# A change to a kernel

A Trainium2 kernel in raw Bass. Each change is traced through the code before it is run; then its result is given, and at the end why.

## The inputs

From the reference program:

~~~python
kernel_name = 'mk_metaformer_d4_conv_nchw256_r4_2789e0'
~~~

The reference program's inputs, by name, type and shape:

~~~text
x: float32 [4, 64, 16, 16]
L0_conv_W: float32 [64, 64]
L0_conv_b: float32 [64]
L0_ffn_Wr: float32 [64, 8]
L0_ffn_br: float32 [8]
L0_ffn_W1: float32 [8, 64, 128]
L0_ffn_b1: float32 [8, 128]
L0_ffn_W2: float32 [8, 128, 64]
L0_ffn_b2: float32 [8, 64]
L0_ffn_gamma: float32 [64]
L0_ffn_beta: float32 [64]
L1_conv_w1: float32 [64, 64, 1, 1]
L1_conv_b1: float32 [64]
L1_conv_w3: float32 [64, 64, 3, 3]
L1_conv_b3: float32 [64]
L1_conv_w5: float32 [64, 64, 5, 5]
L1_conv_b5: float32 [64]
L1_conv_wq: float32 [32, 64, 1, 1]
L1_conv_bq: float32 [32]
L1_conv_wk: float32 [32, 64, 1, 1]
L1_conv_bk: float32 [32]
L1_conv_wv: float32 [64, 64, 1, 1]
L1_conv_bv: float32 [64]
L1_conv_sigma: float32 []
L1_conv_ca_w1: float32 [4, 64, 1, 1]
L1_conv_ca_w2: float32 [64, 4, 1, 1]
L1_conv_sa_w: float32 [1, 2, 7, 7]
L1_conv_tail_w: float32 [64, 128, 1, 1]
L1_conv_tail_b: float32 [64]
L1_ffn_Wg: float32 [64, 8]
L1_ffn_bg: float32 [8]
L1_ffn_W1: float32 [8, 64, 256]
L1_ffn_b1: float32 [8, 256]
L1_ffn_W2: float32 [8, 256, 64]
L1_ffn_b2: float32 [8, 64]
L2_conv_conv_w: float32 [64, 256]
L2_conv_gamma: float32 [64]
L2_conv_beta: float32 [64]
L2_ffn_gate_w: float32 [64, 8]
L2_ffn_gate_b: float32 [8]
L2_ffn_W1: float32 [8, 64, 128]
L2_ffn_b1: float32 [8, 128]
L2_ffn_W2: float32 [8, 128, 64]
L2_ffn_b2: float32 [8, 64]
L3_conv_Wk: float32 [64, 64]
L3_conv_bk: float32 [64]
L3_conv_Wq: float32 [64, 64]
L3_conv_bq: float32 [64]
L3_conv_Wv: float32 [64, 64]
L3_conv_bv: float32 [64]
L3_conv_Wr: float32 [64, 64]
L3_conv_br: float32 [64]
L3_conv_w_dw: float32 [64, 2]
L3_ffn_gate_w: float32 [64, 8]
L3_ffn_gate_b: float32 [8]
L3_ffn_W1: float32 [8, 64, 128]
L3_ffn_b1: float32 [8, 128]
L3_ffn_W2: float32 [8, 128, 64]
L3_ffn_b2: float32 [8, 64]
~~~

## The kernel

This version passes the check below. Parts that the changes do not touch are left out, as marked.

~~~python
import math
import numpy as np
import concourse.bass as bass
from concourse import mybir
from contextlib import ExitStack
BATCH, CH, SIDE = 4, 64, 16
PIX = SIDE * SIDE
HALVES, INNER = 2, BATCH // 2
PART = HALVES * CH
COLS = INNER * PIX
TILES = COLS // 128
EXPERTS, TOP_K = 8, 2
HIDDEN = [128, 256, 128, 128]
# ... lines 14 to 33 left out
        at, spans[pack] = 0, {}
# ... lines 35 to 39 left out
def metaformer(nc, a):
    F32, F16, BF16 = mybir.dt.float32, mybir.dt.float16, mybir.dt.bfloat16
    ALU, ACT, AX = mybir.AluOpType, mybir.ActivationFunctionType, mybir.AxisListType.X
    mm, tr = nc.tensor.matmul, nc.tensor.transpose
    act = nc.scalar.activation
    V, G = nc.vector, nc.gpsimd
    SPANS, WIDTHS = pack_plan()
    with ExitStack() as ctx:
        def sb(name, shape, dt=F32):
            return ctx.enter_context(nc.sbuf_tensor(name, shape, dt))
        def sem(name):
            return ctx.enter_context(nc.semaphore(name))
        both = [ctx.enter_context(nc.psum_tensor(f"banks{2 * i}{2 * i + 1}", [128, 1024], F32)) for i in range(2)]
        bank = [both[i // 2][:, (i % 2) * 512:(i % 2 + 1) * 512] for i in range(4)]
# ... lines 54 to 57 left out
        w1_hi = [sb(f"w1_hi{l}", [128, EXPERTS * HIDDEN[l]], F16) for l in range(4)]
        w1_lo = [sb(f"w1_lo{l}", [128, EXPERTS * HIDDEN[l]], F16) for l in range(4)]
        w2 = [sb(f"w2_{l}", [128, EXPERTS * CH * HIDDEN[l] // 128]) for l in range(4)]
# ... lines 61 to 71 left out
        squares = sb("squares", [PART, COLS])
        log_var = sb("log_var", [PART, COLS])
        rstd = sb("rstd", [PART, COLS])
        normed = 3 * [sb(f"normed{k}", [PART, COLS]) for k in range(3)]
        x = [x_in] + (3 * [sb(f"x{k}", [PART, COLS]) for k in range(3)])[:8]
# ... lines 77 to 83 stand in the diff
            o, w = SPANS[p][name]
            return pack[p][:, o:o + w]
        def chunk(t, j):
            return t[:, j * PIX:(j + 1) * PIX]
        def tile(t, i):
            return t[:, i * 128:(i + 1) * 128]
        names = """act_chain ao_ps att_exp att_in att_ps attn bn_ab bn_out bn_ps bn_rstd bn_stats bn_var borders_zero c_tok
            ca_cl ca_e ca_h ca_in ca_r ca_s cbam_done conv_done conv_loaded conv_out conv_split ctx_ps
            ctx_sb dist dve_chain e_key e_lev field_bias final_ps first_loaded gated_c gauss_loaded haar
# ... lines 93 to 104 stand in the diff
        def _(sp):
            sp.dma_start(x_in[:, :], a["x"]).then_inc(S["x_loaded"], 16)
            sp.dma_start(pack["l0"][:, :], a["pack_l0"]).then_inc(S["l0_loaded"], 16)
            sp.dma_start(stage[0][:, :], a["w1_0"]).then_inc(S["w1_loaded0"], 16)
            sp.dma_start(w2[0][:, :], a["w2_0"]).then_inc(S["w2_loaded0"], 16)
# ... lines 110 to 112 left out
            sp.dma_start(stage[1][:, :], a["w1_1"]).then_inc(S["w1_loaded1"], 16)
            sp.dma_start(w2[1][:, :], a["w2_1"]).then_inc(S["w2_loaded1"], 16)
            sp.dma_start(toeplitz[:, :], a["toeplitz"]).then_inc(S["toeplitz_loaded"], 16)
            sp.dma_start(pack["l2"][:, :], a["pack_l2"]).then_inc(S["l2_loaded"], 16)
            sp.dma_start(gauss[:, :], a["gauss"]).then_inc(S["gauss_loaded"], 16)
            for l in (2, 3):
                sp.dma_start(stage[l][:, :], a[f"w1_{l}"]).then_inc(S[f"w1_loaded{l}"], 16)
                sp.dma_start(w2[l][:, :], a[f"w2_{l}"]).then_inc(S[f"w2_loaded{l}"], 16)
            sp.dma_start(pack["l3"][:, :], a["pack_l3"]).then_inc(S["l3_loaded"], 16)
            for j in range(INNER):
                sp.wait_ge(S["x_ready"], 2 * 8 + j + 1 - 2)
                sp.dma_start(a["out"][:, j * PIX:(j + 1) * PIX], chunk(x[8], j)).then_inc(S["out_stored"], 16)
            sp.wait_ge(S["out_stored"], 32)
        mixer = [sb(f"mixer{i}", [128, COLS]) for i in range(6)]
        rs2, qnorm, lognorm, rnorm, unit, t_rows = mixer
        O, QK, gated, cbam, ao_n, nonlocal_ = mixer
        upsampled, bn_in, bn_relu = mixer[0:3]
        ekey, query, qtok = mixer[0], mixer[1], mixer[2:6]
        usum = sb("usum", [128, INNER])
        usum_wide = sb("usum_wide", [128, INNER * 128])
# ... lines 133 to 139 stand in the diff
        x1_beta = sb("x1_beta", [PART, COLS])
        rt = {n: sb(f"rt_{n}", [128, 64]) for n in "logit shifted exp eq r oh1 rest oh2 mask picked weight rem rem2".split()}
        rs_ = {n: sb(f"rts_{n}", [128, 8]) for n in "peak i1 peak2 i2 sum inv".split()}
        parts = sb("parts", [128, TILES * 48], BF16)
        rows = sb("rows", [48, COLS], BF16)
        conv_b = sb("conv_b", [128, 1])
        neg_scale = sb("neg_scale", [128, 1])
# ... lines 147 to 149 left out
        L = [sb(f"L{h}", [96, COLS]) for h in range(2)]
        simil, attn = relu_sim, sq_sim
        v_rows = sb("v_rows", [128, 8 * 65])
# ... lines 153 to 163 left out
        bn = sb("bn", [128, 24])
        fbias = sb("fbias", [128, 8])
        peak = sb("peak", [128, 8])
        Z = sb("Z", [128, 8])
        iZ = sb("iZ", [128, 8])
# ... lines 169 to 174 stand in the diff
        mix_bd = sb("mix_bd", [128, 256])
        att = [sb(f"att{i}", [128, 6 * 64]) for i in range(4)]
        att_s = sb("att_s", [128, 24])
        att_sum = sb("att_sum", [128, 128])
        wr_scaled = sb("wr_scaled", [128, 64])
        bias_out = sb("bias_out", [128, 1])
        SETUP = 10
        NE = EXPERTS
# ... lines 183 to 188 left out
        def repeat(ap, n):
            return ap.unsqueeze(1).broadcast_to([ap.shape[0], n, ap.shape[1]])
        def g8(ap):
            return ap.rearrange("p (g e) -> p g e", e=8)
# ... lines 193 to 199 left out
            def link(self, ins):
                self.mark(ins)
                self.eng.wait_ge(self.sem, self.n)
        def x_count(k, j):
            return 2 * (k - 1) + j + 1
# ... lines 205 to 211 stand in the diff
                for j in range(INNER):
                    ready(j)
                    mm(bank[4 + j][:, 0:PIX], P("first", "center"), chunk(src, j), start=True, stop=True)\
                        .then_inc(S["ln_centered"], 1)
                for j in range(INNER):
                    pe.wait_ge(S["ln_squared"], 2 * k + j + 1)
                    mm(bank[6 + j][:, 0:PIX], P("first", "average"), chunk(squares, j), start=True, stop=True)\
                        .then_inc(S["ln_variance"], 1)
            def x_ready(k):
                return lambda j: pe.wait_ge(S["x_ready"], x_count(k, j))
            def experts(l, k):
                fc, base = fc_of[l], unit_base[l]
                if l:
                    pe.wait_ge(S["ln_out"], 2 * k + 2)
                    pe.wait_ge(S[f"l{l}_loaded"], 16)
                    for i in range(TILES):
                        last = mm(bank[7][:, i * 16:(i + 1) * 16], tile(normed[k], i), P(f"l{l}", "router"),
                                  start=True, stop=True)
                    last.then_inc(S["route_logits"], 1)
                pe.wait_ge(S["split_lo"], 4 * (l + 1))
                pe.wait_ge(S["split_hi"], 4 * (l + 1))
                pe.wait_ge(S[f"w1_split{l}"], 2)
                pe.wait_ge(S[f"w2_loaded{l}"], 16)
# ... lines 235 to 279 stand in the diff
            pe.wait_ge(S["ln_out"], 2)
            for i in range(TILES):
                last = mm(tile(bank[4], i), tile(normed[0], i), P("l0", "W"), start=True, stop=True)
            last.then_inc(S["l0_t"], 1)
            for j in range(INNER):
                pe.wait_ge(S["l0_xn"], j + 1)
                for h in range(HALVES):
                    for m in range(2):
                        at = j * PIX + m * 128
# ... lines 289 to 292 left out
            for j in range(INNER):
                pe.wait_ge(S["l0_simsq"], 2 * j + 2)
                for m in range(2):
                    for h in range(HALVES):
                        at = (2 * j + m) * 128 + 64 * h
# ... lines 298 to 301 left out
            norm(1, x[1], x_ready(1))
            pe.wait_ge(S["usum_ready"], 2)
            for j in range(INNER):
                last = mm(bank[7][:, 16 * j:16 * j + 16], usum_wide[:, j * 128:(j + 1) * 128], P("l0", "router"),
# ... lines 306 to 312 stand in the diff
            pe.wait_ge(S["v_hi"], 4)
            pe.wait_ge(S["v_lo"], 4)
            image = lambda ap: ap.rearrange("p (b y x) -> p b y x", b=INNER, x=SIDE)
            for t in range(TAPS):
                dy, dx = divmod(t, 5)
# ... lines 318 to 327 left out
            last.then_inc(S["qk_done"], 1)
            pe.wait_ge(S["ca_in"], 1)
            mm(bank[3][0:8, 0:4], P("l1", "ca1"), stats[:, :], start=True, stop=True).then_inc(S["ca_h"], 1)
            for i in range(TILES):
                last = mm(tile(bank[2], i), tile(O, i), P("l1", "wv"), start=True, stop=True)
            last.then_inc(S["v_rows_ps"], 1)
            pe.wait_ge(S["small_loaded"], 64)
            pe.wait_ge(S["ca_r"], 1)
            mm(bank[3][:, 0:2], ca2[0:8, :], ca_in[:, :], start=True, stop=True).then_inc(S["ca_s"], 1)
            def distances(j):
                for h in range(HALVES):
                    for m in range(2):
                        at = j * PIX + m * 128
# ... lines 341 to 343 left out
            pe.wait_ge(S["qk_lin"], 4)
            pe.wait_ge(S["qk_sq"], 4)
            pe.wait_ge(S["pool_setup"], SETUP)
# ... lines 347 to 349 left out
                last = tr(tile(bank[3], i % 2 * 2 + i // 2), tile(gated, i), P("l0", "identity"))
            last.then_inc(S["c_tok"], 1)
            distances(1)
            pe.wait_ge(S["toeplitz_loaded"], 16)
            pe.wait_ge(S["v_rows"], 1)
            pe.wait_ge(S["sa_in"], 2)
            feats = sa_feat[:, :].rearrange("p (c b n h) -> p c n b h", c=2, b=INNER, n=2)
            for c in range(2):
                for n in range(2):
                    at = 8 * c + 4 * n
                    last = mm(bank[2][0:4, 0:PIX], sa_feat[:, at:at + 4], toeplitz[:, (2 * c + n) * PIX:(2 * c + n + 1) * PIX],
                              start=c + n == 0, stop=c + n == 2)
            last.then_inc(S["sa_ps"], 1)
            pe.wait_ge(S["qk_sb"], 1)
            for j in range(INNER):
                pe.wait_ge(S["attn"], 2 * j + 2)
                for r in range(4):
                    for m in range(2):
                        for h in range(HALVES):
                            i = 2 * j + h
                            at = i * 512 + m * PIX + r
# ... lines 371 to 375 left out
                if j == 0:
                    pe.wait_ge(S["sa_map"], 1)
# ... lines 378 to 380 left out
                    last.then_inc(S["sa_bc"], 1)
            pe.wait_ge(S["cbam_done"], 1)
            for j in range(INNER):
                mm(bank[2 + j][:, 0:PIX], P("l1", "tail0"), chunk(cbam, j), start=True, stop=False)
                pe.wait_ge(S["nonlocal_in"], j + 1)
                mm(bank[2 + j][:, 0:PIX], P("l1", "tail1"), chunk(nonlocal_, j), start=False, stop=True)\
                    .then_inc(S["tail"], 1)
# ... lines 388 to 408 left out
                last = tr(tile(bank[3], i), tile(U, i), P("l0", "identity"))
# ... lines 410 to 413 left out
            last.then_inc(S["q_ps"], 1)
            pe.wait_ge(S["vtok"], 1)
# ... lines 416 to 422 left out
            last.then_inc(S["v3_ps"], 1)
            def to_tokens(b, src, n):
                for i in range(TILES):
                    last = tr(tile(bank[b], i), tile(src, i), P("l0", "identity"))
                last.then_inc(S["tok_ps"], 1)
# ... lines 428 to 433 left out
            pe.wait_ge(S["v3_rows"], 1)
# ... lines 435 to 438 left out
            pe.wait_ge(S["q_sb"], 1)
            for i in range(TILES):
                last = tr(tile(bank[1], i), tile(qtok[3], i), P("l0", "identity"))
            last.then_inc(S["qc_ps"], 1)
            pe.wait_ge(S["tok_a"], 2)
# ... lines 444 to 449 left out
            pe.wait_ge(S["tok_a"], 4)
            pe.wait_ge(S["tok_d"], 2)
# ... lines 452 to 463 left out
            pe.wait_ge(S["qc_sb"], 1)
# ... lines 465 to 471 left out
        def _(sc):
            sc.dma_start(pack["first"][:, :], a["pack_first"]).then_inc(S["first_loaded"], 16)
            nc.scalar.preload_act_table_set("natural_log_exp_and_others")
            st = Steps(sc, "act_chain")
            def norm(k):
                eps = P("first", "eps6" if LN_EPS[k] == 1e-6 else "eps5")
                for j in range(INNER):
                    sc.wait_ge(S["ln_centered"], 2 * k + j + 1)
                    act(chunk(squares, j), bank[4 + j][:, 0:PIX], ACT.Square).then_inc(S["ln_squared"], 1)
                marks = []
                for j in range(INNER):
                    sc.wait_ge(S["ln_variance"], 2 * k + j + 1)
                    marks.append(st.mark(act(chunk(log_var, j), bank[6 + j][:, 0:PIX], ACT.Ln, bias=eps)))
                for j in range(INNER):
# ... lines 486 to 497 stand in the diff
                    sc.wait_ge(S["moe_hidden"], base + u + 1)
                    if u >= 3:
# ... lines 500 to 509 stand in the diff
                act(chunk(rs2, j), chunk(log_var, j), ACT.Exp, scale=-1.0).then_inc(S["l0_rs2"], 1)
            for j in range(INNER):
                sc.wait_ge(S["l0_q"], j + 1)
                st.link(act(chunk(lognorm, j), chunk(qnorm, j), ACT.Ln, scale=float(CH)))
                act(chunk(rnorm, j), chunk(lognorm, j), ACT.Exp, scale=-0.5).then_inc(S["l0_rn"], 1)
            for i in range(BATCH):
                sc.wait_ge(S["l0_sim"], i + 1)
# ... lines 517 to 527 stand in the diff
                sc.wait_ge(S["ln_out"], 2 * 3 + j + 1)
                for h in range(HALVES):
                    act(pads[h][64 * h:64 * h + 64, j, 2:2 + SIDE, 2:2 + SIDE],
                        grid(chunk(normed[3], j)[64 * h:64 * h + 64, :]), ACT.Copy).then_inc(S["v_hi"], 1)
            sc.wait_ge(S["conv_done"], 1)
            sc.wait_ge(S["pool_setup"], SETUP)
# ... lines 534 to 536 left out
            sc.wait_ge(S["qk_sb"], 1)
            for h in range(HALVES):
                act(R[h][32:64, :], QK[64 * h:64 * h + 32, :], ACT.Square).then_inc(S["qk_sq"], 1)
                act(L[h][64:96, :], QK[64 * h + 32:64 * h + 64, :], ACT.Square).then_inc(S["qk_sq"], 1)
            sc.wait_ge(S["ca_cl"], 1)
            act(ca[:, 2:4], ca[:, 0:2], ACT.Exp, scale=-1.0).then_inc(S["ca_e"], 1)
            sc.wait_ge(S["neg_scale"], 1)
            for i in range(BATCH):
                sc.wait_ge(S["dist"], i + 1)
                cut = slice(i * 512, (i + 1) * 512)
                st.link(act(simil[:, cut], bank[4 + i][:, :], ACT.Exp, scale=neg_scale[:, 0:1]))
                act(attn[:, cut], simil[:, cut], ACT.Exp, bias=P("first", "minus_one")).then_inc(S["attn"], 1)
                if i == 2:
                    sc.wait_ge(S["sa_cl"], 1)
# ... lines 551 to 558 stand in the diff
            act(bn[:, 13:14], bn[:, 12:13], ACT.Exp, scale=-0.5).then_inc(S["bn_rstd"], 1)
            sc.wait_ge(S["bn_ab"], 2)
            for j in range(INNER):
                act(chunk(bn_relu, j), chunk(bn_in, j), ACT.Relu, bias=bn[:, 16:17], scale=bn[:, 14:15])\
# ... lines 563 to 570 stand in the diff
                act(chunk(ekey, j), chunk(bank[0], j), ACT.Exp, bias=fbias[:, j:j + 1], accum_out=Z[:, j:j + 1])\
                    .then_inc(S["e_key"], 1)
            for j in range(INNER):
                act(chunk(elev[0], j), chunk(normed[7], j), ACT.Exp, bias=fbias[:, 2 + 3 * j:3 + 3 * j],
                    accum_out=Z[:, 2 + 3 * j:3 + 3 * j]).then_inc(S["e_lev"], 1)
            for j in range(INNER):
                sc.wait_ge(S["field_bias"], 3 + j)
# ... lines 578 to 581 left out
            sc.wait_ge(S["q_in"], 1)
            act(qtok[2][:, :], qtok[1][:, :], ACT.Exp).then_inc(S["q_exp"], 1)
            for n, (b, name) in enumerate(((0, "ek"), (6, "e0"), (3, "e1"), (4, "e2"))):
                sc.wait_ge(S["tok_ps"], (1, 2, 5, 6)[n])
                act(tok[name][:, :], bank[b][:, :], ACT.Copy).then_inc(S["tok_a"], 1)
            sc.wait_ge(S["att_in"], 1)
# ... lines 588 to 595 stand in the diff
            TT, TS, STT = V.tensor_tensor, V.tensor_scalar, V.scalar_tensor_tensor
            def rmax(out, in_):
                return V.tensor_reduce(out, in_, AX, ALU.max)
            def rsum(out, in_):
                return V.tensor_reduce(out, in_, AX, ALU.add)
            def norm(k):
                for j in range(INNER):
                    ve.wait_ge(S["ln_rstd"], 2 * k + j + 1)
                    TT(chunk(normed[k], j), bank[4 + j][:, 0:PIX], chunk(rstd, j), ALU.mult).then_inc(S["ln_out"], 1)
            def split(k, l):
                for j in range(INNER):
                    for h in range(HALVES):
                        ve.wait_ge(S["split_hi"], 4 * l + 2 * j + h + 1)
                        here, other = slice(64 * h, 64 * h + 64), slice(64 - 64 * h, 128 - 64 * h)
                        TT(chunk(split_x[h], j)[other, :], chunk(normed[k], j)[here, :], chunk(split_x[h], j)[here, :],
                           ALU.subtract).then_inc(S["split_lo"], 1)
            def top2(logit, groups, rank):
# ... lines 613 to 619 left out
                st.link(TT(g8(c("oh1")), g8(c("r")), spread_to(s("i1"), 8), ALU.is_equal))
                st.link(STT(c("rest"), c("oh1"), -3e38, logit, ALU.mult, ALU.add))
                st.link(rmax(s("peak2"), g8(c("rest"))))
                st.link(TT(g8(c("eq")), g8(c("rest")), spread_to(s("peak2"), 8), ALU.is_equal))
                st.link(TT(c("r"), c("eq"), rank[:, 0:n], ALU.mult))
# ... lines 625 to 630 stand in the diff
                st.link(TT(g8(rt["logit"][:, :]), g8(bank[7][:, 0:64]), repeat(P(p, "router_b"), 8), ALU.add))
                st.link(rmax(rs_["peak"][:, :], g8(rt["logit"][:, :])))
                TT(g8(rt["shifted"][:, :]), g8(rt["logit"][:, :]), spread_to(rs_["peak"][:, :], 8), ALU.subtract)\
                    .then_inc(S["route_shift"], 1)
# ... lines 635 to 640 stand in the diff
                st.link(TT(g8(rt["weight"][:, :]), g8(rt["picked"][:, :]), spread_to(rs_["inv"][:, :], 8), ALU.mult))
                part = [parts[:, :].rearrange("p (g a e) -> p g a e", a=3, e=8)[:, :, n, :] for n in range(3)]
                st.link(V.tensor_copy(part[0], g8(rt["weight"][:, :])))
                st.link(TT(g8(rt["rem"][:, :]), g8(rt["weight"][:, :]), part[0], ALU.subtract))
                st.link(V.tensor_copy(part[1], g8(rt["rem"][:, :])))
                TT(part[2], g8(rt["rem"][:, :]), part[1], ALU.subtract).then_inc(S["route_parts"], 1)
# ... lines 647 to 670 stand in the diff
            TT(w1_lo[0][:, :], stage[0][:, :], w1_hi[0][:, :], ALU.subtract).then_inc(S["w1_split0"], 1)
            norm(0)
            for j in range(INNER):
                ve.wait_ge(S["l0_rs2"], j + 1)
                STT(chunk(qnorm, j), bank[6 + j][:, 0:PIX], 1e-16 / CH * LN_EPS[0], chunk(rs2, j), ALU.max, ALU.mult)\
# ... lines 676 to 678 left out
            TT(t_rows[:, :].rearrange("p (g c) -> p g c", c=64), bank[4][:, :].rearrange("p (g c) -> p g c", c=64),
               repeat(P("l0", "b_row"), 8), ALU.add).then_inc(S["l0_t_rows"], 1)
            for j in range(INNER):
                ve.wait_ge(S["l0_rn"], j + 1)
                ve.wait_ge(S["ln_out"], j + 1)
                TT(chunk(unit, j), chunk(normed[0], j), chunk(rnorm, j), ALU.mult).then_inc(S["l0_xn"], 1)
# ... lines 685 to 688 left out
            for j in range(INNER):
                ve.wait_ge(S["l0_mixed"], j + 1)
                TT(chunk(x[1], j), bank[5 + j][:, 0:PIX], chunk(x[0], j), ALU.add).then_inc(S["x_ready"], 1)
            for j in range(INNER):
# ... lines 693 to 696 left out
                V.tensor_copy(usum_wide[:, j * 128:(j + 1) * 128], usum[:, j:j + 1].broadcast_to([128, 128]))\
                    .then_inc(S["usum_ready"], 1)
            split(1, 0)
            ve.wait_ge(S["route_logits0"], 1)
            s4 = lambda name: l0_small[name][:, 0:4]
            c4 = lambda name: g8(l0[name][:, :])
            st.link(STT(c4("logit"), g8(bank[7][:, 0:32]), 1.0 / PIX, repeat(P("l0", "router_b"), 4), ALU.mult, ALU.add))
# ... lines 704 to 709 stand in the diff
            st.link(rsum(l0_small["load"][:, :], l0["prob"][:, :].rearrange("p (g e) -> p e g", e=8)))
            st.link(TS(l0_small["load"][:, :], l0_small["load"][:, :], float(PIX), 1e-30, ALU.mult, ALU.max))
            st.link(V.reciprocal(l0_small["scale"][:, :], l0_small["load"][:, :]))
            capacity = float(math.ceil(BATCH * PIX * 1.25 / NE))
            st.link(TS(l0_small["scale"][:, :], l0_small["scale"][:, :], capacity, 1.0, ALU.mult, ALU.min))
            st.link(TT(c4("scaled"), c4("prob"), repeat(l0_small["scale"][:, :], 4), ALU.mult))
# ... lines 716 to 721 stand in the diff
            st.link(rmax(s4("peak3"), c4("prob2")))
# ... lines 723 to 728 stand in the diff
            by_half = l0["picked"][:, :].rearrange("p (b h e) -> p b h e", b=INNER, h=2)
            inv_half = s4("inv3").rearrange("p (b h) -> p b h", h=2)
# ... lines 731 to 746 stand in the diff
            for j in range(INNER):
                ve.wait_ge(S["ln_out"], 2 * 2 + j + 1)
                STT(chunk(x[2], j), chunk(normed[2], j), P("l0", "gamma"), chunk(x1_beta, j), ALU.mult, ALU.add)\
                    .then_inc(S["x_ready"], 1)
            norm(3)
            ve.wait_ge(S["borders_zero"], 2)
            for j in range(INNER):
                for h in range(HALVES):
                    ve.wait_ge(S["v_hi"], 2 * j + h + 1)
                    here, other = slice(64 * h, 64 * h + 64), slice(64 - 64 * h, 128 - 64 * h)
                    win = lambda rows_: pads[h][rows_, j, 2:2 + SIDE, 2:2 + SIDE]
                    TT(win(other), grid(chunk(normed[3], j)[here, :]), win(here), ALU.subtract).then_inc(S["v_lo"], 1)
            ve.wait_ge(S["l1_loaded"], 16)
            st.link(TS(neg_scale[:, :], P("l1", "sigma"), P("l1", "sigma"), -2.0, ALU.mult, ALU.mult))
            V.reciprocal(neg_scale[:, :], neg_scale[:, :]).then_inc(S["neg_scale"], 1)
# ... lines 762 to 764 left out
            ve.wait_ge(S["qk_done"], 1)
            TS(QK[:, :], bank[1][:, :], P("l1", "qk_b"), None, ALU.add).then_inc(S["qk_sb"], 1)
# ... lines 767 to 769 left out
            ve.wait_ge(S["qk_sb"], 1)
            for h in range(HALVES):
                V.tensor_copy(R[h][0:32, :], QK[64 * h:64 * h + 32, :]).then_inc(S["qk_lin"], 1)
                TS(L[h][0:32, :], QK[64 * h + 32:64 * h + 64, :], -2.0, None, ALU.mult).then_inc(S["qk_lin"], 1)
            ve.wait_ge(S["ca_s"], 1)
            TS(ca[:, 0:2], bank[3][:, 0:2], -80.0, None, ALU.max).then_inc(S["ca_cl"], 1)
            ve.wait_ge(S["v_rows_ps"], 1)
            TT(v_rows[:, :].rearrange("p (g c) -> p g c", c=65)[:, :, 0:64],
               bank[2][:, :].rearrange("p (g c) -> p g c", c=64), repeat(P("l1", "bv_row"), 8), ALU.add)\
                .then_inc(S["v_rows"], 1)
# ... lines 780 to 782 left out
            for j in range(INNER):
                TS(chunk(gated, j), chunk(O, j), ca[:, 6 + j:7 + j], None, ALU.mult).then_inc(S["gated_c"], 1)
            ve.wait_ge(S["c_tok"], 1)
            by_group = bank[3][:, :].rearrange("p (g c) -> p g c", c=64)
            rmax(sa_feat[:, 8:16], by_group).then_inc(S["sa_in"], 1)
            st.link(rsum(sa_feat[:, 0:8], by_group))
            TS(sa_feat[:, 0:8], sa_feat[:, 0:8], 1.0 / CH, None, ALU.mult).then_inc(S["sa_in"], 1)
            ve.wait_ge(S["sa_ps"], 1)
            TS(sa[:, 0:PIX], bank[2][0:4, 0:PIX], -80.0, None, ALU.max).then_inc(S["sa_cl"], 1)
            ve.wait_ge(S["sa_exp"], 1)
            st.link(TS(sa[:, 2 * PIX:3 * PIX], sa[:, PIX:2 * PIX], 1.0, None, ALU.add))
            V.reciprocal(sa[:, 3 * PIX:4 * PIX], sa[:, 2 * PIX:3 * PIX]).then_inc(S["sa_map"], 1)
            def normalise(j):
# ... lines 796 to 801 left out
                TT(chunk(nonlocal_, j), chunk(ao_n, j), chunk(O, j), ALU.add).then_inc(S["nonlocal_in"], 1)
            normalise(0)
            ve.wait_ge(S["sa_bc"], 1)
            TT(cbam[:, :], bank[3][:, :], gated[:, :], ALU.mult).then_inc(S["cbam_done"], 1)
            normalise(1)
            for j in range(INNER):
                ve.wait_ge(S["tail"], j + 1)
                STT(chunk(x[3], j), bank[2 + j][:, 0:PIX], P("l1", "tail_b"), chunk(x[2], j), ALU.add, ALU.add)\
                    .then_inc(S["x_ready"], 1)
# ... lines 811 to 904 left out
                V.tensor_copy(tok[name][:, :], bank[b][:, :]).then_inc(S["tok_d"], 1)
            ve.wait_ge(S["qc_ps"], 1)
            V.tensor_copy(query[:, :], bank[1][:, :]).then_inc(S["qc_sb"], 1)
# ... lines 908 to 939 left out
            for j in range(INNER):
                ve.wait_ge(S["final_ps"], j + 1)
                STT(chunk(x[7], j), bank[1 + j][:, 0:PIX], bias_out[:, 0:1], chunk(x[6], j), ALU.add, ALU.add)\
                    .then_inc(S["x_ready"], 1)
# ... lines 944 to 948 left out
        def _(po):
            po.dma_start(pack["l1"][:, :], a["pack_l1"]).then_inc(S["l1_loaded"], 16)
            po.dma_start(select[:, :], a["select"]).then_inc(S["small_loaded"], 16)
            po.dma_start(ident16[:, :], a["identity16"]).then_inc(S["small_loaded"], 16)
            po.dma_start(ca2[:, :], a["ca2"]).then_inc(S["small_loaded"], 16)
            po.dma_start(spread[:, :], a["spread"]).then_inc(S["small_loaded"], 16)
            setup = Steps(po, "pool_setup")
            for h in range(HALVES):
                G.memset(padded[h][:, :], 0.0).then_inc(S["borders_zero"], 1)
                po.wait_ge(S["borders_zero"], h + 1)
# ... lines 959 to 964 left out
            po.wait_ge(S["l1_loaded"], 16)
            G.tensor_tensor(sig2[:, :], P("l1", "cb1"), P("l1", "cb3"), ALU.add).then_inc(S["pool_chain"], 1)
            po.wait_ge(S["pool_chain"], 1)
            setup.link(G.tensor_tensor(conv_b[:, :], sig2[:, :], P("l1", "cb5"), ALU.add))
            po.wait_ge(S["conv_loaded"], 48)
            taps = conv5[:, :].rearrange("p (y x o) -> p y x o", y=5, x=5)
            t3 = conv3[:, :].rearrange("p (y x o) -> p y x o", y=3, x=3)
            for y in range(3):
                G.tensor_tensor(taps[:, 1 + y, 1:4, :], taps[:, 1 + y, 1:4, :], t3[:, y, :, :], ALU.add)\
                    .then_inc(S["pool_chain"], 1)
            po.wait_ge(S["pool_chain"], 4)
            G.tensor_tensor(taps[:, 2, 2, :], taps[:, 2, 2, :], conv1[:, :], ALU.add).then_inc(S["pool_chain"], 1)
            po.wait_ge(S["pool_chain"], 5)
            G.tensor_copy(conv_hi[:, :], conv5[:, :]).then_inc(S["conv_split"], 1)
            po.wait_ge(S["conv_split"], 1)
            G.tensor_tensor(conv_lo[:, :], conv5[:, :], conv_hi[:, :], ALU.subtract).then_inc(S["conv_split"], 1)
            po.wait_ge(S["l0_loaded"], 16)
            po.wait_ge(S["x_ready"], 2)
            G.tensor_scalar(x1_beta[:, :], x[1][:, :], P("l0", "beta"), None, ALU.add).then_inc(S["l0_x1b"], 1)
            def split_weights(l):
                po.wait_ge(S[f"w1_loaded{l}"], 16)
                G.tensor_copy(w1_hi[l][:, :], stage[l][:, :]).then_inc(S[f"w1_split{l}"], 1)
                po.wait_ge(S[f"w1_split{l}"], 1)
                G.tensor_tensor(w1_lo[l][:, :], stage[l][:, :], w1_hi[l][:, :], ALU.subtract)\
                    .then_inc(S[f"w1_split{l}"], 1)
            for l in (1, 2, 3):
                split_weights(l)
            po.wait_ge(S["l3_loaded"], 16)
# ... lines 993 to 1004 stand in the diff
def _stacked_rows(m):
    return np.concatenate([m, m], axis=0)
def _both_halves(m):
    r, c = m.shape
# ... lines 1009 to 1016 left out
def _gauss_levels():
# ... lines 1018 to 1035 left out
    both = np.concatenate([m.T for m in maps], axis=1).astype(np.float32)
    return both.reshape(2, 128, 2 * PIX).transpose(1, 0, 2).reshape(128, -1)
def kernel(**inputs):
# ... lines 1039 to 1055 left out
    tail = v["L1_conv_tail_w"][:, :, 0, 0]
# ... lines 1057 to 1077 left out
    for l in range(4):
# ... lines 1079 to 1083 left out
        w2 = v[f"L{l}_ffn_W2"].reshape(EXPERTS, f // 128, 128, 64)
# ... lines 1085 to 1105 left out
    wide = np.zeros((2, 31, 31), np.float32)
    wide[:, 12:19, 12:19] = v["L1_conv_sa_w"][0]
    at = np.arange(SIDE)[:, None] - np.arange(SIDE)[None, :] + 15
# ... lines 1109 to 1121 left out
~~~

## The check

Each version is built for the chip and then run in the instruction-level simulator with its race detector on. The run must end, and the outputs must be finite and agree with the reference within bounds. A version can fail by a data race, a semaphore race, a deadlock, NaN or inf, wrong values, a read of memory that it has not written, or a refusal by the build. The simulator fills memory that was never written with NaN and refuses most reads of bytes that still belong to an earlier tile.

## Change 1, to the kernel above

~~~diff
--- before.py
+++ after.py
@@ -77,7 +77,9 @@
         split_x = [sb(f"split_x{h}", [128, COLS], F16) for h in range(HALVES)]
         padded = [sb(f"padded{h}", [128, INNER * PAD_SIDE * PAD_SIDE], F16) for h in range(HALVES)]
         hidden = [sb(f"hidden{i}", [128, 2 * COLS]) for i in range(3)]
-        weight_rows = sb("weight_rows", [PART, 2 * COLS])
+        last_wide = sb("last_wide", [PART, COLS])
+        term_odd = sb("term_odd", [PART, COLS])
+        total_odd = sb("total_odd", [PART, COLS])
         term = [sb(f"term{i}", [PART, COLS]) for i in range(2)]
         total = sb("total", [PART, COLS])
         def P(p, name):
@@ -93,12 +95,12 @@
             k_ps l0_exp l0_exp_in l0_loaded l0_mixed l0_q l0_relu l0_rn l0_rs2 l0_sim l0_simsq l0_t
             l0_t_rows l0_term l0_x1b l0_xn l1_loaded l2_loaded l3_loaded lap_ps lap_sb ln_centered ln_out
             ln_rstd ln_squared ln_variance mix_ps mix_w moe_gelu moe_hidden moe_term moe_total moe_wide
-            moe_wide_sb moe_y neg_scale nonlocal_in out_stored pool_chain pool_setup q_exp q_in q_ps q_sb
-            qc_ps qc_sb qk_done qk_lin qk_sb qk_sq route_exp route_logits route_logits0 route_parts
-            route_rows route_shift route_transposed sa_bc sa_cl sa_exp sa_in sa_map sa_ps small_loaded
-            split_hi split_lo tail toeplitz_loaded tok_a tok_d tok_ps usum_ready v3_ps v3_rows v_hi v_lo
-            v_rows v_rows_ps vtok vtok_ps w0_ps x_loaded x_ready z_ps w1_loaded0 w1_loaded1 w1_loaded2
-            w1_loaded3 w2_loaded0 w2_loaded1 w2_loaded2 w2_loaded3 w1_split0 w1_split1 w1_split2 w1_split3""".split()
+            moe_y moe_y_sb neg_scale nonlocal_in out_stored pool_chain pool_setup q_exp q_in q_ps q_sb qc_ps
+            qc_sb qk_done qk_lin qk_sb qk_sq route_exp route_logits route_logits0 route_parts route_rows
+            route_shift route_transposed sa_bc sa_cl sa_exp sa_in sa_map sa_ps small_loaded split_hi
+            split_lo tail toeplitz_loaded tok_a tok_d tok_ps usum_ready v3_ps v3_rows v_hi v_lo v_rows
+            v_rows_ps vtok vtok_ps w0_ps x_loaded x_ready z_ps w1_loaded0 w1_loaded1 w1_loaded2 w1_loaded3
+            w2_loaded0 w2_loaded1 w2_loaded2 w2_loaded3 w1_split0 w1_split1 w1_split2 w1_split3""".split()
         S = {n: sem(n) for n in names}
         block = ctx.enter_context(nc.Block())
         @block.sync
@@ -133,7 +135,6 @@
         l0 = {n: sb(f"l0_{n}", [128, 32]) for n in "logit shifted prob scaled shifted2 prob2 shifted3 exp3 picked".split()}
         l0_small = {n: sb(f"l0s_{n}", [128, 8]) for n in "peak sum inv load scale peak2 sum2 inv2 peak3 sum3 inv3".split()}
         l0_weight = sb("l0_weight", [128, INNER * EXPERTS])
-        l0_b2w = sb("l0_b2w", [128, INNER * EXPERTS])
         l0_b2s = sb("l0_b2s", [128, INNER])
         relu_sim = sb("relu_sim", [128, BATCH * 512])
         sq_sim = sb("sq_sim", [128, BATCH * 512])
@@ -169,6 +170,7 @@
         spare = [buf[:, i * COLS:(i + 1) * COLS] for buf in hidden for i in range(2)]
         elev, lap = spare[0:3], spare[3:5]
         spare = [buf[:, i * COLS:(i + 1) * COLS] for buf in (relu_sim, sq_sim) for i in range(4)]
+        y_sb = spare
         tok = dict(zip("v l1 l2 ek e0 e1 e2 value".split(), spare))
         qs = sb("qs", [128, 24])
         ctx_bd = sb("ctx_bd", [128, 256])
@@ -205,7 +207,7 @@
         fc_of = [h // 128 for h in HIDDEN]
         unit_base = [sum(NE * fc_of[i] for i in range(l)) for l in range(4)]
         LN_FFN = [1, 4, 6, 8]
-        LN_MIX = [0, 3, 5, 7]
+        TRANSPOSE_AT = 4
         @block.tensor
         def _(pe):
             def norm(k, src, ready):
@@ -235,45 +237,46 @@
                 units = NE * fc
                 def wide(e):
                     if e >= 2:
-                        pe.wait_ge(S["moe_wide_sb"], NE * (l - 1) + e - 1)
+                        pe.wait_ge(S["moe_term"], NE * (l - 1) + e - 1)
                     mm(bank[6 + e % 2][:, :], select[0:48, e * 128:(e + 1) * 128], rows[0:48, :],
                        start=True, stop=True).then_inc(S["moe_wide"], 1)
-                for u in range(units + 1):
-                    if u < units:
-                        e, f = divmod(u, fc)
-                        if u >= 2:
-                            pe.wait_ge(S["moe_gelu"], base + u - 1)
-                        at = e * HIDDEN[l] + f * 128
-                        for h in range(HALVES):
-                            out = both[u % 2][:, h * 512:(h + 1) * 512]
-                            mm(out, w1_hi[l][:, at:at + 128], split_x[h][:, :], start=True, stop=False)
-                            last = mm(out, w1_lo[l][:, at:at + 128], split_x[h][:, :], start=False, stop=True)
-                        last.then_inc(S["moe_hidden"], 1)
-                    if l and u == 3:
+                def down(v):
+                    e, f = divmod(v, fc)
+                    pe.wait_ge(S["moe_gelu"], base + v + 1)
+                    if f == 0 and e >= 2:
+                        pe.wait_ge(S["moe_y_sb"], (NE - 1) * l + e - 1)
+                    for h in range(HALVES):
+                        last = mm(bank[4 + e % 2][64 * h:64 * h + 64, :],
+                                  w2[l][:, (f * NE + e) * CH:(f * NE + e + 1) * CH],
+                                  hidden[v % 3][:, h * 512:(h + 1) * 512], start=f == 0, stop=f == fc - 1)
+                    last.then_inc(S["moe_y"], 1)
+                for u in range(units):
+                    e, f = divmod(u, fc)
+                    if u >= 2:
+                        pe.wait_ge(S["moe_gelu"], base + u - 1)
+                    at = e * HIDDEN[l] + f * 128
+                    for h in range(HALVES):
+                        out = both[u % 2][:, h * 512:(h + 1) * 512]
+                        mm(out, w1_hi[l][:, at:at + 128], split_x[h][:, :], start=True, stop=False)
+                        last = mm(out, w1_lo[l][:, at:at + 128], split_x[h][:, :], start=False, stop=True)
+                    last.then_inc(S["moe_hidden"], 1)
+                    if u:
+                        down(u - 1)
+                    if l and u == TRANSPOSE_AT:
                         pe.wait_ge(S["route_parts"], l)
                         for i in range(TILES):
                             last = tr(bank[7][0:48, :].bitcast(BF16)[:, i * 128:(i + 1) * 128],
                                       parts[:, i * 48:(i + 1) * 48], ident16[:, :])
                         last.then_inc(S["route_transposed"], 1)
-                        pe.wait_ge(S["route_rows"], l)
-                        wide(0)
-                        wide(1)
-                    if u >= 1:
-                        v = u - 1
-                        e, f = divmod(v, fc)
-                        pe.wait_ge(S["moe_gelu"], base + v + 1)
-                        if f == 0 and e >= 2:
-                            if l:
-                                pe.wait_ge(S["moe_term"], (NE - 1) * (l - 1) + e - 1)
-                            else:
-                                pe.wait_ge(S["l0_term"], 2 * (e - 1))
-                        for h in range(HALVES):
-                            last = mm(bank[4 + e % 2][64 * h:64 * h + 64, :],
-                                      w2[l][:, (f * NE + e) * CH:(f * NE + e + 1) * CH],
-                                      hidden[v % 3][:, h * 512:(h + 1) * 512], start=f == 0, stop=f == fc - 1)
-                        last.then_inc(S["moe_y"], 1)
-                        if l and f == fc - 1 and e >= 2:
-                            wide(e)
+                    if l and u > TRANSPOSE_AT and 2 * (u - TRANSPOSE_AT - 1) < NE:
+                        if u == TRANSPOSE_AT + 1:
+                            pe.wait_ge(S["route_rows"], l)
+                        wide(2 * (u - TRANSPOSE_AT - 1))
+                        wide(2 * (u - TRANSPOSE_AT - 1) + 1)
+                if l and units - 1 - TRANSPOSE_AT < NE // 2:
+                    for e in range(2 * (units - 1 - TRANSPOSE_AT), NE):
+                        wide(e)
+                down(units - 1)
             pe.wait_ge(S["first_loaded"], 16)
             norm(0, x[0], lambda j: pe.wait_ge(S["x_loaded"], 16))
             pe.wait_ge(S["l0_loaded"], 16)
@@ -306,7 +309,7 @@
                           start=True, stop=True)
             last.then_inc(S["route_logits0"], 1)
             experts(0, 1)
-            norm(2, total, lambda j: pe.wait_ge(S["l0_term"], 14 + j + 1))
+            norm(2, total, lambda j: pe.wait_ge(S["l0_term"], 16 + j + 1))
             norm(3, x[2], x_ready(2))
             pe.wait_ge(S["conv_split"], 2)
             pe.wait_ge(S["borders_zero"], 2)
@@ -486,12 +489,15 @@
                     sc.wait_ge(st.sem, marks[j])
                     act(chunk(rstd, j), chunk(log_var, j), ACT.Exp, scale=-0.5).then_inc(S["ln_rstd"], 1)
             def split(k, l):
+                nc.scalar.preload_act_table_set("gelu_and_others")
                 for j in range(INNER):
                     sc.wait_ge(S["ln_out"], 2 * k + j + 1)
                     for h in range(HALVES):
                         act(chunk(split_x[h], j)[64 * h:64 * h + 64, :], chunk(normed[k], j)[64 * h:64 * h + 64, :],
                             ACT.Copy).then_inc(S["split_hi"], 1)
-            def experts(l):
+            def tanh_half(out, in_):
+                return act(out, in_, ACT.Tanh, scale=0.5)
+            def experts(l, between):
                 fc, base = fc_of[l], unit_base[l]
                 for u in range(NE * fc):
                     e, f = divmod(u, fc)
@@ -500,10 +506,19 @@
                         sc.wait_ge(S["moe_y"], base + u - 2)
                     act(hidden[u % 3][:, :], both[u % 2][:, :], ACT.Gelu,
                         bias=P(f"l{l}", "e_b1")[:, e * fc + f:e * fc + f + 1]).then_inc(S["moe_gelu"], 1)
+                    between(u)
+                    if u and u % fc == 0:
+                        e = u // fc - 1
+                        sc.wait_ge(S["moe_y"], base + u)
+                        act(y_sb[e], bank[4 + e % 2][:, :], ACT.Identity, bias=P(f"l{l}", "e_b2")[:, e:e + 1])\
+                            .then_inc(S["moe_y_sb"], 1)
                 nc.scalar.preload_act_table_set("natural_log_exp_and_others")
             def route_exp(l):
-                sc.wait_ge(S["route_shift"], l)
-                act(rt["exp"][:, :], rt["shifted"][:, :], ACT.Exp).then_inc(S["route_exp"], 1)
+                def step(u):
+                    if u == 0:
+                        sc.wait_ge(S["route_shift"], l)
+                        tanh_half(rt["exp"][:, :], rt["shifted"][:, :]).then_inc(S["route_exp"], 1)
+                return step
             sc.wait_ge(S["first_loaded"], 16)
             norm(0)
             for j in range(INNER):
@@ -517,11 +532,12 @@
                 act(relu_sim[:, i * 512:(i + 1) * 512], bank[i][:, :], ACT.Relu).then_inc(S["l0_relu"], 1)
             norm(1)
             split(1, 0)
-            for n in range(3):
-                sc.wait_ge(S["l0_exp_in"], n + 1)
-                a_in, a_out = (("shifted", "prob"), ("shifted2", "prob2"), ("shifted3", "exp3"))[n]
-                act(l0[a_out][:, :], l0[a_in][:, :], ACT.Exp).then_inc(S["l0_exp"], 1)
-            experts(0)
+            def image_routing(u):
+                if u < 3:
+                    sc.wait_ge(S["l0_exp_in"], u + 1)
+                    a_in, a_out = (("shifted", "prob"), ("shifted2", "prob2"), ("shifted3", "exp3"))[u]
+                    tanh_half(l0[a_out][:, :], l0[a_in][:, :]).then_inc(S["l0_exp"], 1)
+            experts(0, image_routing)
             norm(2)
             norm(3)
             for j in range(INNER):
@@ -551,8 +567,7 @@
                     act(sa[:, PIX:2 * PIX], sa[:, 0:PIX], ACT.Exp, scale=-1.0).then_inc(S["sa_exp"], 1)
             norm(4)
             split(4, 1)
-            route_exp(1)
-            experts(1)
+            experts(1, route_exp(1))
             norm(5)
             sc.wait_ge(S["bn_var"], 1)
             st.link(act(bn[:, 12:13], bn[:, 11:12], ACT.Ln, bias=P("first", "eps5")))
@@ -563,8 +578,7 @@
                     .then_inc(S["bn_out"], 1)
             norm(6)
             split(6, 2)
-            route_exp(2)
-            experts(2)
+            experts(2, route_exp(2))
             norm(7)
             for j in range(INNER):
                 sc.wait_ge(S["field_bias"], 2)
@@ -588,8 +602,7 @@
             act(att[2][:, :], att[1][:, :], ACT.Exp).then_inc(S["att_exp"], 1)
             norm(8)
             split(8, 3)
-            route_exp(3)
-            experts(3)
+            experts(3, route_exp(3))
         @block.vector
         def _(ve):
             st = Steps(ve, "dve_chain")
@@ -625,6 +638,10 @@
                 st.link(rmax(s("i2"), g8(c("r"))))
                 st.link(TT(g8(c("oh2")), g8(c("r")), spread_to(s("i2"), 8), ALU.is_equal))
                 st.link(TT(c("mask"), c("oh1"), c("oh2"), ALU.add))
+            def exp_of(t, n):
+                st.link(TS(rt["rem"][:, 0:n], t, -1.0, 1.0, ALU.mult, ALU.add))
+                st.link(V.reciprocal(rt["rem2"][:, 0:n], rt["rem"][:, 0:n]))
+                st.link(STT(t, t, 1.0, rt["rem2"][:, 0:n], ALU.add, ALU.mult))
             def route(l):
                 p = f"l{l}"
                 ve.wait_ge(S["route_logits"], l)
@@ -635,6 +652,7 @@
                 ve.wait_ge(S["route_shift"], l)
                 top2(rt["logit"][:, :], 8, P("l0", "rank"))
                 ve.wait_ge(S["route_exp"], l)
+                exp_of(rt["exp"][:, :], 64)
                 st.link(TT(rt["picked"][:, :], rt["mask"][:, :], rt["exp"][:, :], ALU.mult))
                 st.link(rsum(rs_["sum"][:, :], g8(rt["picked" if l == 1 else "exp"][:, :])))
                 st.link(V.reciprocal(rs_["inv"][:, :], rs_["sum"][:, :]))
@@ -647,24 +665,28 @@
                 ve.wait_ge(S["route_transposed"], l)
                 V.tensor_copy(rows[:, :], bank[7][0:48, :].bitcast(BF16)[:, 0:COLS]).then_inc(S["route_rows"], 1)
             def experts(l):
-                fc, base, before = fc_of[l], unit_base[l], (NE - 1) * (l - 1)
-                for e in range(NE):
-                    w = weight_rows[:, (e % 2) * COLS:(e % 2 + 1) * COLS]
-                    ve.wait_ge(S["moe_wide"], NE * (l - 1) + e + 1)
-                    V.tensor_copy(w, bank[6 + e % 2][:, :]).then_inc(S["moe_wide_sb"], 1)
-                    ve.wait_ge(S["moe_wide_sb"], NE * (l - 1) + e + 1)
-                    ve.wait_ge(S["moe_y"], base + (e + 1) * fc)
-                    y, b2 = bank[4 + e % 2], P(f"l{l}", "e_b2")[:, e:e + 1]
-                    if e >= 2:
-                        ve.wait_ge(S["moe_total"], before + e - 1)
-                    if e < NE - 1:
-                        STT(term[e % 2][:, :], y[:, :], b2, w, ALU.add, ALU.mult).then_inc(S["moe_term"], 1)
-                    else:
-                        for j in range(INNER):
-                            st.link(STT(chunk(term[e % 2], j), chunk(y, j), b2, chunk(w, j), ALU.add, ALU.mult))
-                            ve.wait_ge(S["moe_total"], before + NE - 1)
-                            TT(chunk(x[2 * l + 2], j), chunk(term[e % 2], j), chunk(total, j), ALU.add)\
-                                .then_inc(S["x_ready"], 1)
+                base, odd, k = unit_base[l] + NE * fc_of[l], total_odd, NE * (l - 1)
+                for e in range(NE - 1):
+                    w = bank[6 + e % 2]
+                    ve.wait_ge(S["moe_wide"], k + e + 1)
+                    ve.wait_ge(S["moe_y_sb"], (NE - 1) * l + e + 1)
+                    if e % 2 == 0 and e >= 4:
+                        ve.wait_ge(S["moe_total"], NE // 2 * (l - 1) + e // 2 - 1)
+                    out = term[e // 2 % 2] if e % 2 == 0 else odd if e == 1 else term_odd
+                    TT(out[:, :], y_sb[e], w[:, :], ALU.mult).then_inc(S["moe_term"], 1)
+                    if e % 2 and e > 1:
+                        ve.wait_ge(S["moe_term"], k + e + 1)
+                        st.link(TT(odd[:, :], odd[:, :], term_odd[:, :], ALU.add))
+                ve.wait_ge(S["moe_wide"], k + NE)
+                V.tensor_copy(last_wide[:, :], bank[7][:, :]).then_inc(S["moe_term"], 1)
+                ve.wait_ge(S["moe_total"], NE // 2 * l)
+                st.link(TT(odd[:, :], odd[:, :], total[:, :], ALU.add))
+                ve.wait_ge(S["moe_term"], k + NE)
+                ve.wait_ge(S["moe_y"], base)
+                for j in range(INNER):
+                    st.link(STT(chunk(term_odd, j), chunk(bank[4 + (NE - 1) % 2], j),
+                                P(f"l{l}", "e_b2")[:, NE - 1:NE], chunk(last_wide, j), ALU.add, ALU.mult))
+                    TT(chunk(x[2 * l + 2], j), chunk(term_odd, j), chunk(odd, j), ALU.add).then_inc(S["x_ready"], 1)
             ve.wait_ge(S["w1_loaded0"], 16)
             V.tensor_copy(w1_hi[0][:, :], stage[0][:, :]).then_inc(S["w1_split0"], 1)
             ve.wait_ge(S["w1_split0"], 1)
@@ -704,6 +726,7 @@
             st.link(rmax(s4("peak"), c4("logit")))
             TT(c4("shifted"), c4("logit"), spread_to(s4("peak"), 8), ALU.subtract).then_inc(S["l0_exp_in"], 1)
             ve.wait_ge(S["l0_exp"], 1)
+            exp_of(l0["prob"][:, :], 32)
             st.link(rsum(s4("sum"), c4("prob")))
             st.link(V.reciprocal(s4("inv"), s4("sum")))
             st.link(TT(c4("prob"), c4("prob"), spread_to(s4("inv"), 8), ALU.mult))
@@ -716,6 +739,7 @@
             st.link(rmax(s4("peak2"), c4("scaled")))
             TT(c4("shifted2"), c4("scaled"), spread_to(s4("peak2"), 8), ALU.subtract).then_inc(S["l0_exp_in"], 1)
             ve.wait_ge(S["l0_exp"], 2)
+            exp_of(l0["prob2"][:, :], 32)
             st.link(rsum(s4("sum2"), c4("prob2")))
             st.link(V.reciprocal(s4("inv2"), s4("sum2")))
             st.link(TT(c4("prob2"), c4("prob2"), spread_to(s4("inv2"), 8), ALU.mult))
@@ -723,6 +747,7 @@
             TT(c4("shifted3"), c4("prob2"), spread_to(s4("peak3"), 8), ALU.subtract).then_inc(S["l0_exp_in"], 1)
             top2(l0["prob2"][:, :], 4, P("l0", "rank"))
             ve.wait_ge(S["l0_exp"], 3)
+            exp_of(l0["exp3"][:, :], 32)
             st.link(TT(l0["picked"][:, :], rt["mask"][:, 0:32], l0["exp3"][:, :], ALU.mult))
             st.link(rsum(s4("sum3"), c4("picked")))
             st.link(V.reciprocal(s4("inv3"), s4("sum3")))
@@ -731,16 +756,19 @@
             for h in range(HALVES):
                 r = slice(64 * h, 64 * h + 64)
                 st.link(TT(g8(l0_weight[r, :]), by_half[r, :, h, :], spread_to(inv_half[r, :, h], 8), ALU.mult))
-            st.link(TT(g8(l0_b2w[:, :]), g8(l0_weight[:, :]), repeat(P("l0", "e_b2"), 2), ALU.mult))
-            st.link(rsum(l0_b2s[:, :], g8(l0_b2w[:, :])))
-            for j in range(INNER):
-                st.link(TS(chunk(total, j), chunk(normed[1], j), l0_b2s[:, j:j + 1], None, ALU.add))
+            for j in range(INNER):
+                w = l0_weight[:, j * 8:j * 8 + 8]
+                st.link(TT(l0_b2s[:, j:j + 1], w[:, NE - 1:NE], P("l0", "e_b2")[:, NE - 1:NE], ALU.mult))
+                TS(chunk(total, j), chunk(normed[1], j), l0_b2s[:, j:j + 1], None, ALU.add).then_inc(S["l0_term"], 1)
             for e in range(NE):
-                ve.wait_ge(S["moe_y"], e + 1)
+                if e < NE - 1:
+                    ve.wait_ge(S["moe_y_sb"], e + 1)
+                else:
+                    ve.wait_ge(S["moe_y"], NE)
+                y = y_sb[e] if e < NE - 1 else bank[4 + e % 2]
                 for j in range(INNER):
-                    if e:
-                        ve.wait_ge(S["l0_term"], 2 * (e - 1) + j + 1)
-                    STT(chunk(total, j), chunk(bank[4 + e % 2], j), l0_weight[:, j * 8 + e:j * 8 + e + 1],
+                    ve.wait_ge(S["l0_term"], 2 * e + j + 1)
+                    STT(chunk(total, j), chunk(y, j), l0_weight[:, j * 8 + e:j * 8 + e + 1],
                         chunk(total, j), ALU.mult, ALU.add).then_inc(S["l0_term"], 1)
             norm(2)
             ve.wait_ge(S["l0_x1b"], 1)
@@ -993,12 +1021,12 @@
             G.tensor_tensor(bias_out[:, :], P("l3", "br"), P("l3", "dw0"), ALU.mult).then_inc(S["pool_setup"], 1)
             G.tensor_tensor(wr_scaled[:, :], P("l3", "wr"), P("l3", "dw0_row"), ALU.mult).then_inc(S["pool_setup"], 1)
             def accumulate(l):
-                before = (NE - 1) * (l - 1)
-                for e in range(NE - 1):
-                    if e:
-                        po.wait_ge(S["moe_total"], before + e)
-                    po.wait_ge(S["moe_term"], before + e + 1)
-                    G.tensor_tensor(total[:, :], (total if e else x[2 * l + 1])[:, :], term[e % 2][:, :], ALU.add)\
+                before = NE // 2 * (l - 1)
+                for n in range(NE // 2):
+                    if n:
+                        po.wait_ge(S["moe_total"], before + n)
+                    po.wait_ge(S["moe_term"], NE * (l - 1) + 2 * n + 1)
+                    G.tensor_tensor(total[:, :], (total if n else x[2 * l + 1])[:, :], term[n % 2][:, :], ALU.add)\
                         .then_inc(S["moe_total"], 1)
             for l in (1, 2, 3):
                 accumulate(l)
~~~

### Trace

1. The hunks in order.
- Buffers: `weight_rows` becomes `last_wide`, `term_odd`, `total_odd`.
- Names: `moe_wide_sb` leaves, `moe_y_sb` enters; `l0_b2w` goes.
- `y_sb = spare` aliases the eight 512-column slices of `relu_sim` and `sq_sim`.
- `LN_MIX` gives way to `TRANSPOSE_AT = 4`.
- PE `experts`: `down(v)` on banks 4/5 waits on `moe_y_sb`; `wide(e)` on banks 6/7 waits on `moe_term`; the wides are issued two per unit after unit 4.
- `norm(2)` waits for `l0_term` 17 and 18.
- ACT: gelu table preload in `split`; Tanh replaces the routing Exp, inside `between(u)`; an Identity evacuation into `y_sb[e]`.
- DVE: `exp_of`, a new `experts`, a new layer-0 sum.
- Pool: `accumulate` takes four even terms per layer.

2. Buffers. `weight_rows` was 2·512·4 = 4096 bytes per partition and the three new tensors are 6144. With `l0_b2w` (64 bytes) gone, growth is about 2 KiB; the total cannot be formed from the printed lines. The semaphore count is unchanged.

3. `y_sb` slices 0 to 6 are written by ACT after `sc.wait_ge(S["moe_y"], base + u)`. In layer 0, PE's matmuls for the mix precede its expert matmuls, and the Trainium skill (TensorE: Matmul & The Clock Gate) says MATMULs start and complete in program order. A `moe_y` increment therefore follows those reads of the similarity buffers. The later `tok` reads are partly in lines left out.

4. Does layer-0 routing block itself? ACT's `image_routing(0)` comes after gelu 0, which needs `moe_hidden` 1, which needs `split_lo` 4. DVE runs `split(1, 0)` before it waits for `l0_exp`, so that is supplied. Steps 1 and 2 alternate `l0_exp_in` and `l0_exp` correctly, and PE in layer 0 waits for nothing from the routing.

5. Layer-0 sum: two `l0_term` increments come from the initial TS, then two per expert. Expert 0 waits for 1 and 2, expert 7 for 15 and 16, and the end is 18, which agrees with `16 + j + 1`. Bias: `y_sb` carries `e_b2` for experts 0 to 6, and the initial term adds `w[:, 7] * e_b2[7]`.

6. `exp_of`: t = tanh(x/2), and (1+t)/(1−t) = exp(x). Shifted logits are at most 0, so 1−t is at least 1 and the reciprocal is finite. For very negative x the loss is absolute, near 1e-7. `rt["rem"]` is rewritten only later, in `route`, on linked instructions.

7. DVE `route(l)` against ACT: `route_exp` now follows gelu 0 of the layer. Could DVE sit in `route` before `split`? That DVE order is in lines left out. However, `route` also waits for `route_transposed`, which even before the change came after PE's hidden units, and those need `split_lo`. The passing kernel therefore had to split first.

8. Layer 2 or 3 (fc = 1, 8 units), run by hand. ACT writes `y_sb[e]` after gelu e+1 and `down(e)`. PE at u=5 issues wide 0, 1; at u=6 wide 2, 3; at u=7 wide 4, 5; after the loop wide 6, 7, then `down(7)`. `wide(5)` wants `moe_term` k+4, so term 3, so `y_sb[3]`, which ACT writes at its u=4 after `down(3)`, issued at PE's u=4. `wide(7)` wants term 5, so `y_sb[5]`, at ACT's u=6 after `down(5)`, issued at PE's u=6. All producers precede.

9. Layer 1 (`HIDDEN[1] = 256`, fc = 2, 16 units, k = 0). ACT's line `if u and u % fc == 0` writes `y_sb[u // 2 - 1]` after gelu u, waiting for `moe_y` base+u, that is `down(u-1)`. So `y_sb[0]` is at u=2, `y_sb[1]` at u=4, `y_sb[2]` at u=6, `y_sb[3]` at u=8. The PE schedule of wides is the same function of u as in step 8, although experts now finish half as fast.

10. PE in layer 1, trip by trip.
- u=4: transposes after `route_parts` 1.
- u=5: `route_rows` 1, then wide 0 and 1 with no term wait.
- u=6: `hidden(6)`, `down(5)`; `wide(2)` wants `moe_term` 1 and `wide(3)` wants 2. Term 1 needs `y_sb[1]`, available from ACT's u=4 after `down(3)`. These pass.
- u=7: `hidden(7)` and `down(6)` are issued. `wide(4)` wants `moe_term` 3: term 2 needs `y_sb[2]`, from ACT's u=6 after gelu 6 and `down(5)`. That passes.
- Still u=7: `wide(5)` runs `pe.wait_ge(S["moe_term"], NE * (l - 1) + e - 1)`, which is 4.

11. Can the fourth `moe_term` arrive? DVE's e=3 first runs `ve.wait_ge(S["moe_y_sb"], (NE - 1) * l + e + 1)`, which is 11. Layer 0 gave 7, and layer 1 has given 3 by then, so 10. The eleventh is `y_sb[3]`, which ACT issues at u=8 after `sc.wait_ge(S["moe_hidden"], base + u + 1)`, that is base+9, and after `moe_y` base+8. Base+9 is `hidden(8)` and base+8 is `down(7)`. PE issues both in its trip u=8, behind the blocked `wide(5)`.

12. Does another source of `moe_term` break this ring? Its only increments are DVE's term TT and the `last_wide` copy, which sits after the e loop. `moe_y_sb` is incremented only by ACT's Identity. PE's queue cannot skip the wait: the reorder the Trainium skill describes is only LDWEIGHTS pulled ahead of in-flight MATMULs, and this is a semaphore the program waits for. The ring PE → DVE → ACT → PE is closed on every schedule.

13. Remaining places. Pool's count `NE * (l - 1) + 2 * n + 1` matches even terms 1, 3, 5, 7, and `term[n % 2]` matches `term[e // 2 % 2]`. DVE's reuse waits of `moe_total` +1 and +2 cover the buffers. The final STT has one PSUM tensor input and SBUF otherwise, which is legal.

14. Weighing. Buffers, counts and arithmetic hold, and layers 2 and 3 would flow. In layer 1 the pairing of wides per unit outruns the two-unit experts: `wide(5)` at u=7 needs an expert output whose last hidden half is consumed only at u=8. That is certain rather than timing-dependent, and no earlier fault was found. The forecast is a deadlock in layer 1.

Verdict before the run: it deadlocks (chance of passing: 3 in 100).

### Result

The version deadlocked.

~~~text
DeadlockException: Deadlock detected!
simulate(): machine quiescent with 38 timeline(s) still parked — deadlock:
  core 0 I-1090: parked on SemWait { wait: SyncWait { sync_type: semaphore, id: 166, ant_name: Some("moe_hidden"), wait_mode: sem_ge_imm, wait_value: Some(17), wait_reg: None }, receive_overhead_ns: 4 }
  core 0 I-1636: parked on SemWait { wait: SyncWait { sync_type: semaphore, id: 171, ant_name: Some("moe_y_sb"), wait_mode: sem_ge_imm, wait_value: Some(11), wait_reg: None }, receive_overhead_ns: 7 }
  core 0 I-2098: parked on SemWait { wait: SyncWait { sync_type: semaphore, id: 167, ant_name: Some("moe_term"), wait_mode: sem_ge_imm, wait_value: Some(5), wait_reg: None }, receive_overhead_ns: 35 }
  core 0 I-490: parked on SemWait { wait: SyncWait { sync_type: semaphore, id: 167, ant_name: Some("moe_term"), wait_mode: sem_ge_imm, wait_value: Some(4), wait_reg: None }, receive_overhead_ns: 29 }
[cut]
~~~

## Trying a fix

Step 11 found this. The tensor engine is parked on `moe_term` 4 in `wide(5)`, Vector on `moe_y_sb` 11, Scalar on `moe_hidden` 17, and Pool's `moe_term` 5 follows. `wide(e)` may come no earlier than trip `(e - 1) * fc`; `2 // fc` wides per trip keep that bound.

~~~diff
--- before.py
+++ after.py
@@ -269,9 +269,9 @@
                                       parts[:, i * 48:(i + 1) * 48], ident16[:, :])
                         last.then_inc(S["route_transposed"], 1)
-                    if l and u > TRANSPOSE_AT and 2 * (u - TRANSPOSE_AT - 1) < NE:
+                    if l and u > TRANSPOSE_AT and 2 // fc * (u - TRANSPOSE_AT - 1) < NE:
                         if u == TRANSPOSE_AT + 1:
                             pe.wait_ge(S["route_rows"], l)
-                        wide(2 * (u - TRANSPOSE_AT - 1))
-                        wide(2 * (u - TRANSPOSE_AT - 1) + 1)
+                        for n in range(2 // fc):
+                            wide(2 // fc * (u - TRANSPOSE_AT - 1) + n)
                 if l and units - 1 - TRANSPOSE_AT < NE // 2:
                     for e in range(2 * (units - 1 - TRANSPOSE_AT), NE):
~~~

With `fc` 2, `wide(e)` is issued at trip 5 + e. `wide(5)` comes at 10 and needs trip 8; `wide(7)` comes at 12 and needs exactly 12, whose `hidden` and `down(11)` precede it. All eight are issued by trip 12, and `fc` 1 is unchanged. No buffer or count grows. The remaining risk is a fault hidden behind the deadlock: the accuracy of `exp_of`, or the reuse of `spare` in left-out lines. Chance of passing: 85 in 100.

The patched version passed the check.

The run confirms that the new schedule ends with correct outputs in the simulator; the patched version was not run on a chip. The patch cures the ring and keeps the change. In layer 1 it also places wides 1 to 4 on trips 6 to 9, although their old trips were already safe, so some freedom to issue them early is given up. `2 // fc` would be 0 for `fc` above 2, which no layer has.

## Why change 1 failed

The deciding rule is in the code: a wait in one engine's stream depends on work that stands later in that same stream. The ring does not depend on timing, so a chip would hang as well (not run).

Before the change, `wide(e)` for `e >= 2` came only after the last `down` half of expert e, under `if l and f == fc - 1 and e >= 2`. The schedule thus followed the experts for either value of `fc`.

The trace in hindsight. The forecast was right, and steps 10 and 11 decided it. Step 6 is too narrow where it says that `rt["rem"]` is rewritten only in `route`, since each later call of `exp_of` in layer 0 rewrites it too, also on linked instructions. Step 4 holds for PE's own waits only: through `moe_gelu` 2 PE also waits for ACT's `l0_exp_in` 1, which DVE supplies from `route_logits0`, and PE issues that before its layer-0 experts, so no ring closes there. Step 7 inferred the DVE order of `split` and `route`, which stands in lines left out, from printed waits, and step 3 left the `tok` reads open. The patched version keeps `y_sb`, `exp_of` and the counts, so in the simulator the doubts of steps 3 and 7 settle in the change's favour and the arithmetic and counts of steps 5, 6 and 13 hold; the space total of step 2 also fits.

To carry over. When a change moves waits to fixed trips of one engine's unrolled loop, run the loop for each layer shape and check that every producer behind the wait is issued before it in that engine's stream; here a schedule good for one unit per expert closed a ring at two.
